# A change to a kernel

A Trainium2 kernel in raw Bass. Each change is traced through the code before it is run; then its result is given, and at the end why.

## The inputs

From the reference program:

~~~python
kernel_name = 'mk_xattn_ffn_d1_seqx_r4_7472c3'
~~~

The reference program's inputs, by name, type and shape:

~~~text
x: float32 [64, 128, 512]
ctx_2048: float32 [64, 128, 512]
L0_xattn_Wq: float32 [512, 2048]
L0_xattn_Wk: float32 [512, 512]
L0_xattn_Wv: float32 [512, 512]
L0_xattn_Wo: float32 [2048, 512]
L0_xattn_q_norm_w: float32 [128]
L0_xattn_k_norm_w: float32 [128]
L0_ffn_gate_w: float32 [12, 512]
L0_ffn_w1: float32 [12, 64, 512]
L0_ffn_w2: float32 [12, 512, 64]
L0_ffn_w3: float32 [12, 64, 512]
~~~

## The kernel

This version passes the check below. Parts that the changes do not touch are left out, as marked.

~~~python
from contextlib import ExitStack
import numpy as np
import concourse.bass as bass
from concourse import mybir
from concourse.alu_op_type import AluOpType as ALU
NB, SEQ, HID = 64, 128, 512
NH, NG, HD = 16, 4, 128
HPG = NH // NG
NC = HID // 128
NU = NB * NG
T = NB * SEQ
E, F = 12, 64
CAP = -(-T * 5 // (4 * E))
NT = -(-CAP // 128)
CP = NT * 128
STRIDE = 2 * CP
LIST1 = E * STRIDE
SPARE = LIST1 + E * CP
# ... lines 19 to 21 left out
def experts(nc, gt, w13, w2T, out):
    f32, i32 = mybir.dt.float32, mybir.dt.int32
    ACT = mybir.ActivationFunctionType
    wait, wait_apart, sem, pb, ident, ones_b, macc, xn2_d, table_d = (gt[k] for k in (
        "wait", "wait_apart", "sem", "pb", "ident", "ones_b", "macc", "xn2_d", "table_d"))
    with ExitStack() as ctx:
        def sb(name, shape, dt=f32):
            return ctx.enter_context(nc.sbuf_tensor(name, shape, dt))
        tot, first_n = sb("tot", [128, E]), sb("first_n", [128, E], i32)
        w13_s = [sb(f"w13_{i}", [128, NC, 2 * F]) for i in range(2)]
        w2_s = [sb(f"w2_{i}", [F, HID]) for i in range(2)]
        from_i = [sb(f"from_{i}", [128, NT, 2], i32) for i in range(2)]
        to_i = [sb(f"to_{i}", [128, NT, 2], i32) for i in range(2)]
        xg = [sb(f"xg_{i}", [128, NT, HID]) for i in range(2)]
        xgT = sb("xgT", [128, NC, CP])
        h3, g13, eg, hT = (sb(nm, [F, CP]) for nm in ("h3", "g13", "eg", "hT"))
        yb = [sb(f"yb_{i}", [128, NT, HID]) for i in range(2)]
        T_B, H_B, Y_B = [pb[0], pb[1], pb[6], pb[7]], pb[2:4], pb[4:6]
# ... lines 40 to 57 left out
        HALF = [(0, 512), (512, CP)]
        CNT = [(NT + 1) // 2, NT // 2]
        PAIRS = E // 2
        def join(eng, p):
            eng.wait_ge(s_n, 1)
            for e in range(p, E, 2):
                n = eng.value_load(first_n[0:1, e:e + 1], min_val=0, max_val=CAP)
                eng.dma_start(table_d[bass.ds(n + e * STRIDE, CP), :],
                              table_d[LIST1 + e * CP:LIST1 + (e + 1) * CP, :]).then_inc(d_join[p], 16)
        @block.sync
        def _(sp):
# ... lines 69 to 72 left out
            def entries(j, i):
                return table_d[bass.ds((2 * j + i) * STRIDE, CP), :].rearrange("(p t) o -> p t o", t=NT)
# ... lines 75 to 78 left out
            def ahead_3(j, i):
                n = (j + 1 + i, 1 - i)
                wait_apart(sp, (d_g[1 - i], 16 * NT * (j + i + 1)))
# ... lines 82 to 84 left out
            def ahead_2(j, i):
                wait_apart(sp, (w2_used[i], j + 1))
                load_w2(j + 1, i)
                wait_apart(sp, (d_add[i], 16 * NT * (j + 1)))
# ... lines 89 to 93 left out
            for p in range(2):
                sp.wait_ge(d_join[p], 16 * (E // 2))
            sp.dma_start(table_d[0:E * STRIDE, :].rearrange("(e s) o -> e s o", e=E)[:, CAP:CP, :],
                         table_d[SPARE + CAP:SPARE + CP, :][None, :, :].broadcast_to([E, CP - CAP, 2])
# ... lines 98 to 103 left out
            sp.wait_ge(d_g[0], 16 * NT)
# ... lines 105 to 115 left out
        def _(pool):
            def gather(j, i):
                wait_apart(pool, (d_from[i], 16 * j + 16), (xg_used[i], j))
                for t in range(NT):
                    nc.gpsimd.indirect_dma_start(
                        out=xg[i][:, t, :], out_offset=None, in_=xn2_d,
                        in_offset=bass.IndirectOffsetOnAxis(ap=from_i[i][:, t, 0:1], axis=0),
                        bounds_check=T - 1, oob_is_err=False).then_inc(d_g[i], 16)
            def scatter_add(j, i):
                e = 2 * j + i
                wait_apart(pool, (d_to[i], 16 * j + 16), (d_add[1 - i], 16 * NT * (j + i)))
                for t in range(NT):
# ... lines 128 to 144 left out
            for e in range(E - 4, E):
                scatter_add(e // 2, e % 2)
            for i in range(2):
                pool.wait_ge(d_add[i], 16 * NT * PAIRS)
        @block.tensor
        def _(pe):
            def transposes(j, i):
                e = 2 * j + i
                pe.wait_ge(d_g[i], 16 * NT * (j + 1))
                for t in range(NT):
                    wait(pe, ev_done, NT * e + max(0, t - 3))
                    for c in range(NC):
# ... lines 157 to 159 left out
            def up(j, i):
                e = 2 * j + i
                pe.wait_ge(tr_done, NT * (e + 1))
                pe.sem_inc(xg_used[i], 1)
                pe.wait_ge(d_w13[i], 16 * (j + 1))
                pe.wait_ge(ev_done, NT * (e + 1))
                for k, (lo, hi) in enumerate(HALF):
                    wait(pe, g_done, 2 * e)
                    for c in range(NC):
                        mm = nc.tensor.matmul(H_B[k][:, 0:hi - lo], w13_s[i][:, c, :], xgT[:, c, lo:hi],
                                              start=(c == 0), stop=(c == NC - 1))
                    mm.then_inc(h_done, 1)
            def down(j, i):
# ... lines 173 to 175 left out
                for t in range(NT):
# ... lines 177 to 180 left out
                pe.wait_ge(y_done[(NT - 1) % 2], CNT[(NT - 1) % 2] * (e + 1))
# ... lines 182 to 187 left out
            nc.tensor.matmul(pb[0][:, 0:2 * E], ones_b[:, :], macc[:, :], start=True, stop=True).then_inc(s_tot, 1)
# ... lines 189 to 197 left out
        def weigh_outputs(eng, scaled, p, j, i):
            e = 2 * j + i
            wait(eng, d_to[i], 16 * j + 16)
            wait(eng, d_add[i], 16 * NT * j)
            for n, t in enumerate(range(p, NT, 2)):
                eng.wait_ge(y_done[p], CNT[p] * e + n + 1)
                scaled(yb[i][:, t, :], Y_B[p][:, :], to_i[i][:, t, 1:2].bitcast(f32)).then_inc(yev_done[p], 1)
        @block.scalar
        def _(act):
            def first_half(j, i):
                e = 2 * j + i
                wait(act, h_done, 2 * e)
                for t in range(NT):
                    act.wait_ge(tr_done, NT * e + t + 1)
                    nc.scalar.copy(xgT[:, :, t * 128:(t + 1) * 128],
                                   T_B[t % 4][:, :].rearrange("p (c t) -> p c t", c=NC)).then_inc(ev_done, 1)
                wait(act, g_done, 2 * e)
                for k, (lo, hi) in enumerate(HALF):
                    act.wait_ge(h_done, 2 * e + k + 1)
                    nc.scalar.copy(h3[:, lo:hi], H_B[k][F:2 * F, 0:hi - lo]).then_inc(h3_done, 1)
# ... lines 218 to 234 left out
        def _(dve):
            def products(j, i):
                e = 2 * j + i
                wait(dve, hs_done, e)
                for k, (lo, hi) in enumerate(HALF):
                    dve.wait_ge(h3_done, 2 * e + k + 1)
                    nc.vector.tensor_tensor(g13[:, lo:hi], H_B[k][0:F, 0:hi - lo], h3[:, lo:hi],
# ... lines 242 to 258 left out
            nc.vector.tensor_scalar(tot[:, :], pb[0][:, 0:E], float(CAP), None, ALU.min).then_inc(s_min, 1)
# ... lines 260 to 270 left out
def build(nc, x, xT, cT, wq, wk, wv, wo, qw, kw, gateT, w13, w2T, out):
# ... lines 272 to 275 left out
    xn2_d = nc.dram_tensor("xn2_scratch", (T, HID), f32, kind="Internal").ap()
    table_d = nc.dram_tensor("token_table", (SPARE + CP, 2), i32, kind="Internal").ap()
    def wait(eng, sem, n, apart=False):
        if isinstance(n, int) and n <= 0:
            return
        if apart:
            wait_apart(eng, (sem, n))
        else:
            eng.wait_ge(sem, n)
    def wait_apart(eng, *pairs):
        with ExitStack() as regs:
            values = []
            for s, n in pairs:
                if not isinstance(n, int):
                    reg = regs.enter_context(eng.register(f"wait_{s.name}_{nc.next_id()}"))
                    eng.reg_add(reg, n, 0)
                    n = reg
                values.append((s, n))
            eng.wait_ge(s_const, 1)
            for s, n in values:
                if not (isinstance(n, int) and n <= 0):
                    eng.wait_ge(s, n)
    keep = ExitStack()
    with keep:
        def sem(name):
            return keep.enter_context(nc.semaphore(name))
        def psum(name):
            return keep.enter_context(nc.psum_tensor(name, [128, 512], f32))
        ident = keep.enter_context(nc.sbuf_tensor("ident", [128, 128], f32))
        ones_b = keep.enter_context(nc.sbuf_tensor("ones_b", [128, 128], bf16))
        macc = keep.enter_context(nc.sbuf_tensor("macc", [128, 2 * E], bf16))
        pb = [psum(f"pb{i}") for i in range(8)]
        s_table, s_const = sem("s_table_scattered"), sem("s_const")
        with ExitStack() as ctx:
            def sb(name, shape, dt=f32):
                return ctx.enter_context(nc.sbuf_tensor(name, shape, dt))
            wqp = [sb(f"wq_{p}", [128, NC, NH * HD], f32r) for p in ("hi", "lo")]
            wkvp = [sb(f"wkv_{p}", [128, 2, NC, NG * HD], f32r) for p in ("hi", "lo")]
            wop = [sb(f"wo_{p}", [128, NH, HID], f32r) for p in ("hi", "lo")]
            xp = [sb(f"x_{p}", [128, NC, 128], f32r) for p in ("hi", "lo")]
            cp = [sb(f"c_{p}", [128, NC, 128], f32r) for p in ("hi", "lo")]
            qp = [sb(f"q_{p}", [128, HPG, 128], f32r) for p in ("hi", "lo")]
            k_parts = sb("k_parts", [128, NG, 2, 128], f32r)
            kp = [k_parts[:, :, p, :] for p in range(2)]
            vp = [sb(f"v_{p}", [128, NG, HD], f32r) for p in ("hi", "lo")]
            ptp = [sb(f"pt_{p}", [128, HPG, 128], f32r) for p in ("hi", "lo")]
            otp = [sb(f"ot_{p}", [128, HPG, 128], f32r) for p in ("hi", "lo")]
            work = sb("work", [128, 8, 512])
            q_nat, probs, k_nat, xn2 = (work[:, i, :] for i in range(4))
            raw, x_stat, x_res = (work[:, i, :] for i in range(4, 7))
            junk = work[:, 7, :].rearrange("p (h t) -> p h t", h=4)
            xn2T = k_nat
            tri = sb("tri", [128, 128], bf16)
            gate = sb("gate", [128, NC, E])
            iota12 = sb("iota12", [128, E])
            mean_w = sb("mean_w", [128, 128])
            sentinel = sb("sentinel", [128, NT, 2], i32)
            small = sb("small", [128, 160])
            at = [0]
            def sm(n, dt=f32):
                v = small[:, at[0]:at[0] + n]
                at[0] += n
                return v if dt is f32 else v.bitcast(dt)
            smax, nmax, psums, rsums = sm(4), sm(4), sm(4), sm(4)
            q_ssq, q_ms, q_rms = sm(4), sm(4), sm(4)
            k_ssq, k_ms, k_rms = sm(4), sm(4), sm(4)
            neghalf = sm(4)
            bn_x, mv_x, eps_x = sm(6), sm(2), sm(1)
            bn_2, mv_2, ve_2, rstd_2 = sm(6), sm(2), sm(1), sm(1)
            wqk, qw_s, kw_s = sm(1), sm(1), sm(1)
            lg, top8, idx8, idxf = sm(E), sm(8), sm(8, u32), sm(2)
            mask = sm(E, bf16)
            posm, pos2, over = sm(2 * E), sm(2), sm(2)
            dst, tokf, entry = sm(2, i32), sm(1), sm(4, i32)
            entry_t = entry.rearrange("p (k o) -> p k o", k=2)
# ... lines 351 to 357 stand in the diff
            df_done, e10_done, den_done, w0_done, w1_done = (sem(n) for n in (
                "diff_done", "exp_diff_done", "den10_done", "w0_done", "w1_done"))
            w_mean, w_cent, w_hi, w_lo = sem("w_mean"), sem("w_centred"), sem("w_hi"), sem("w_lo")
            wqk_done = sem("wqk_done")
            c_hi, c_lo, x_hi, x_lo = sem("c_hi"), sem("c_lo"), sem("x_hi"), sem("x_lo")
            k_done, v_done, q_done = sem("k_done"), sem("v_done"), sem("q_done")
            k_cp, k_sq, k_m, k_r, k_sc, k_tr, k_hi, k_lo = (sem(n) for n in (
                "k_copied", "k_squared", "k_meansq", "k_rms", "k_scaled", "k_transposed", "k_hi", "k_lo"))
            v_hi, v_lo = sem("v_hi"), sem("v_lo")
            q_cp, q_sq, q_m, q_r, q_tr, q_hi, q_lo = (sem(n) for n in (
                "q_copied", "q_squared", "q_meansq", "q_rms", "q_transposed", "q_hi", "q_lo"))
            sc_half, s2_cp = sem("scores_half"), sem("scores_copied")
            sc_done, mx_done, nm_done, exp_done, rs_done, p_done = (sem(n) for n in (
                "scores_done", "max_done", "negmax_done", "exp_done", "rsum_done", "probs_done"))
            pt_done, pt_hi, pt_lo, ot_done, ot_hi, ot_lo = (sem(n) for n in (
                "pt_done", "pt_hi", "pt_lo", "ot_done", "ot_hi", "ot_lo"))
            wo_used, wo_done, x1_done, b2_done, mv2_done, ve2_done, r2_done, xn2_done = (sem(n) for n in (
                "wo_used", "wo_done", "x1_done", "bn2_done", "mv2_done", "ve2_done", "rstd2_done", "xn2_done"))
            bx_done, mvx_done, eps_done = sem("bnx_done"), sem("mvx_done"), sem("eps_done")
            xt_done, xt_cp, lg_done, lg_cp, t8, i8, ixf, mk = (sem(n) for n in (
                "xn2T_done", "xn2T_copied", "logits_done", "logits_copied", "top8_done", "idx8_done",
                "idxf_done", "mask_done"))
            pos_done, pm, p2, ov, ovb, d0, d1, dst_rdy, tok_i, tok_n, mac = (sem(n) for n in (
# ... lines 381 to 421 stand in the diff
                    sp.dma_start(raw_v, cT[b]).then_inc(d_c, 16)
                def load_x(b):
                    wait(sp, c_lo, b + 1)
                    sp.dma_start(raw_v, xT[b]).then_inc(d_x, 16)
                def load_stat(b):
                    wait(sp, bx_done, b)
                    sp.dma_start(x_stat, x[b]).then_inc(d_xs, 16)
                def load_res(b):
                    wait_apart(sp, (xn2_done, b), (d_x1, 16 * b))
                    sp.dma_start(x_res, x[b]).then_inc(d_xr, 16)
                def store_x1(b):
                    wait(sp, x1_done, b + 1)
                    sp.dma_start(out[bass.ds(b * 128, 128), :], x_res).then_inc(d_x1, 16)
# ... lines 435 to 443 stand in the diff
                        load_c(b + 1)
                        load_stat(b + 1)
                    if not first:
                        store_x1(b - 1)
                    if not last:
                        load_x(b + 1)
                    if not first:
                        store_xn2(b - 1)
                        load_res(b)
                body(0, first=True)
                body(1)
                with sp.Fori(2, NB - 1) as b:
                    body(b)
                body(NB - 1, last=True)
                store_x1(NB - 1)
                store_xn2(NB - 1)
                sp.wait_ge(d_x1, 16 * NB)
                sp.wait_ge(d_xn2, 16 * NB)
                sp.wait_ge(d_sent, 32)
# ... lines 463 to 475 stand in the diff
                    for c in range(NC):
                        for a, b_ in PARTS:
                            mm = nc.tensor.matmul(bank[:, :], lhs[a][:, c, :], rhs[b_][:, c, :],
# ... lines 479 to 493 stand in the diff
                    if g == 0:
                        wait(pe, k_cp, b + 1)
                    if g == 1:
                        wait(pe, k_lo, b + 1)
                    project(Q_B, xp, [w[:, :, g * 512:(g + 1) * 512] for w in wqp]).then_inc(q_done, 1)
                def transpose_q(b, g):
                    u = 4 * b + g
                    wait(pe, q_cp, u + 1)
                    wait(pe, q_lo, u)
                    for h in range(HPG):
                        tr = nc.tensor.transpose(QT_B[:, h * 128:(h + 1) * 128],
                                                 q_nat[:, h * 128:(h + 1) * 128], ident[:, :])
                    tr.then_inc(q_tr, 1)
                def transpose_k(b):
                    wait(pe, k_sc, b + 1)
                    wait(pe, q_cp, 4 * b + 1)
                    for g in range(NG):
# ... lines 511 to 513 left out
                def scores(b, g):
# ... lines 515 to 519 left out
                    for h in range(HPG):
                        bank, at_h = (S0_B, S1_B)[h // 2], 256 * (h % 2)
                        nc.tensor.matmul(bank[:, at_h:at_h + 256], qp[0][:, h, :], k_parts[:, g, :, :],
                                         start=True, stop=False)
                        mm = nc.tensor.matmul(bank[:, at_h:at_h + 128], qp[1][:, h, :], kp[0][:, g, :],
                                              start=False, stop=True)
                        if h == 1:
                            mm.then_inc(sc_half, 1)
                    mm.then_inc(sc_done, 1)
                def transpose_p(b, g):
                    u = 4 * b + g
                    wait(pe, p_done, u + 1)
                    wait(pe, pt_lo, u)
                    for h in range(HPG):
                        tr = nc.tensor.transpose(PT_B[:, h * 128:(h + 1) * 128],
                                                 probs[:, h * 128:(h + 1) * 128], ident[:, :])
                    tr.then_inc(pt_done, 1)
                def attend(b, g):
                    u = 4 * b + g
                    wait(pe, v_lo, b + 1)
                    wait(pe, pt_lo, u + 1)
                    wait(pe, ot_lo, u)
                    if g == 3:
                        wait(pe, pos_read_count, b)
                    for n, (a, b_) in enumerate(PARTS):
                        mm = nc.tensor.matmul(OT_B[:, :], vp[a][:, g, :], ptp[b_][:, :, :],
                                              start=(n == 0), stop=(n == 2))
# ... lines 547 to 552 stand in the diff
                            wait(pe, x1_done, b)
                    for n, (a, b_) in enumerate(PARTS):
                        mm = nc.tensor.matmul(WO_B[:, :], otp[a][:, h, :], wop[b_][:, g * HPG + h, :],
                                              start=(g == 0 and h == 0 and n == 0),
                                              stop=(g == NG - 1 and h == HPG - 1 and n == 2))
                    if h == HPG - 1:
                        mm.then_inc(wo_used, 1)
                def transpose_x(b, last=False):
                    wait(pe, xn2_done, b + 1)
                    if not last:
                        wait(pe, v_lo, b + 2)
                    for c in range(NC):
                        tr = nc.tensor.transpose(V_B[:, c * 128:(c + 1) * 128],
                                                 xn2[:, c * 128:(c + 1) * 128], ident[:, :])
                    tr.then_inc(xt_done, 1)
                def route(b):
                    wait(pe, xt_cp, b + 1)
                    for c in range(NC):
                        mm = nc.tensor.matmul(V_B[:, 0:E], xn2T[:, c * 128:(c + 1) * 128], gate[:, c, :],
                                              start=(c == 0), stop=(c == NC - 1))
                    mm.then_inc(lg_done, 1)
                def positions(b, last=False):
                    wait(pe, mk, b + 1)
                    wait(pe, mac, b + 1)
                    wait(pe, ot_lo, NU if last else 4 * b + 7)
                    nc.tensor.matmul(OT_B[:, 0:2 * E], tri[:, :], mask, start=True, stop=False)
# ... lines 579 to 589 stand in the diff
                def body(b, first=False, last=False):
                    for g in range(NG):
                        has_prev = not (first and g == 0)
                        has_next = not (last and g == NG - 1)
                        prev = (b, g - 1) if g else (b - 1, NG - 1)
                        nxt = (b, g + 1) if g < NG - 1 else (b + 1, 0)
                        scores(b, g)
                        if has_prev:
                            attend(*prev)
                        if g == 3 and not last:
                            keys(b + 1)
                            values(b + 1)
                        if has_next:
                            queries(*nxt)
                        if g == 2 and not first:
                            transpose_x(b - 1)
                        if has_prev:
# ... lines 607 to 614 left out
                        if g == 2 and not first:
                            route(b - 1)
                        if g == 3 and not first:
                            positions(b - 1)
                        if has_prev:
                            out_project(*prev, 2)
                            out_project(*prev, 3)
                body(0, first=True)
                body(1)
                with pe.Fori(2, NB - 1) as b:
                    body(b)
                body(NB - 1, last=True)
                attend(NB - 1, NG - 1)
                for h in range(HPG):
                    out_project(NB - 1, NG - 1, h)
                transpose_x(NB - 1, last=True)
                route(NB - 1)
# ... lines 632 to 643 stand in the diff
                    wait(act, v_done, b)
                    nc.scalar.copy(cp[0][:, :, :], raw_v).then_inc(c_hi, 1)
                def split_x(b):
                    wait(act, d_x, 16 * (b + 1))
                    wait(act, q_done, 4 * b)
                    nc.scalar.copy(xp[0][:, :, :], raw_v).then_inc(x_hi, 1)
                def copy_k(b):
                    wait(act, k_done, b + 1)
                    wait(act, k_tr, b)
                    wait(act, lg_done, b - 1)
                    nc.scalar.copy(k_nat, Q_B[:, :]).then_inc(k_cp, 1)
                def split_k(b):
                    wait(act, k_tr, b + 1)
                    wait(act, sc_done, 4 * b)
                    if isinstance(b, int) and b == 0:
                        act.wait_ge(wqk_done, 1)
                    nc.scalar.activation(kp[0], Q_B[:, :].rearrange("p (g t) -> p g t", g=NG),
                                         ACT.Copy, scale=wqk).then_inc(k_hi, 1)
                def split_v(b):
                    wait(act, v_done, b + 1)
                    wait(act, ot_done, 4 * b)
                    nc.scalar.copy(vp[0][:, :, :], V_B[:, :].rearrange("p (g t) -> p g t", g=NG)).then_inc(v_hi, 1)
                def copy_q(b, g):
# ... lines 667 to 670 left out
                    nc.scalar.copy(q_nat, Q_B[:, :]).then_inc(q_cp, 1)
                def split_q(b, g):
# ... lines 673 to 675 left out
                    nc.scalar.copy(qp[0][:, :, :], QT_B[:, :].rearrange("p (h t) -> p h t", h=HPG)).then_inc(q_hi, 1)
                def copy_s2(b, g):
                    u = 4 * b + g
                    wait(act, pt_done, u)
                    for k, done in enumerate((sc_half, sc_done)):
                        wait(act, done, u + 1)
                        nc.scalar.copy(probs[:, 256 * k:256 * k + 256].rearrange("p (h t) -> p h t", h=2),
                                       (S0_B, S1_B)[k][:, :].rearrange("p (h s t) -> p h s t", h=2, s=2)[:, :, 1, :]
                                       ).then_inc(s2_cp, 1)
                def exps(b, g):
                    u = 4 * b + g
                    wait(act, nm_done, u + 1)
                    for h in range(HPG):
# ... lines 689 to 691 left out
                    ex.then_inc(exp_done, 1)
                def split_p(b, g):
                    u = 4 * b + g
                    wait(act, pt_done, u + 1)
                    wait(act, ot_done, u)
                    nc.scalar.copy(ptp[0][:, :, :], PT_B[:, :].rearrange("p (h t) -> p h t", h=HPG)).then_inc(pt_hi, 1)
                def split_o(b, g):
                    u = 4 * b + g
                    wait(act, ot_done, u + 1)
                    wait(act, wo_used, u)
                    nc.scalar.copy(otp[0][:, :, :], OT_B[:, :].rearrange("p (h t) -> p h t", h=HPG)).then_inc(ot_hi, 1)
                def exp_diff(b):
                    wait(act, df_done, b + 1)
                    wait(act, w1_done, b)
                    nc.scalar.activation(e10, diff, ACT.Exp).then_inc(e10_done, 1)
                def copy_xt(b, keys_after=True):
                    wait(act, xt_done, b + 1)
# ... lines 709 to 717 stand in the diff
                split_q(0, 0)
                def body(b, first=False, last=False):
                    for g in range(NG):
                        prev = (b, g - 1) if g else (b - 1, NG - 1)
                        nxt = (b, g + 1) if g < NG - 1 else (b + 1, 0)
                        copy_s2(b, g)
                        if not (first and g == 0):
                            split_o(*prev)
                        exps(b, g)
                        if g == 3 and not last:
                            split_x(b + 1)
                            copy_k(b + 1)
                        if not (last and g == NG - 1):
                            copy_q(*nxt)
                        if g == 0:
                            split_v(b)
# ... lines 734 to 739 left out
                        if not (last and g == NG - 1):
                            split_q(*nxt)
                        split_p(b, g)
                        if g == 0 and not last:
                            split_c(b + 1)
                body(0, first=True)
                body(1)
                with act.Fori(2, NB - 1) as b:
                    body(b)
                body(NB - 1, last=True)
                split_o(NB - 1, NG - 1)
                copy_xt(NB - 1, keys_after=False)
                exp_diff(NB - 1)
            @block.vector
            def _(dve):
                def minus(part, whole):
                    return nc.vector.tensor_tensor(part[1], whole, part[0].bitcast(f32), ALU.subtract)
                nc.vector.memset(mean_w[:, :], 1.0 / HID).then_inc(s_mw, 1)
                nc.vector.memset(neghalf, -0.5)
                nc.vector.memset(macc[:, :], 0.0)
                nc.vector.memset(list_off[:, 0:1], 0.0)
# ... lines 761 to 775 stand in the diff
                def all3(parts):
                    return [p[:, :, :] for p in parts]
                def split_c(b):
                    wait(dve, c_hi, b + 1)
                    minus(all3(cp), raw_v).then_inc(c_lo, 1)
                def split_x(b):
                    wait(dve, x_hi, b + 1)
                    minus(all3(xp), raw_v).then_inc(x_lo, 1)
                def stats_x(b):
                    wait(dve, d_xs, 16 * (b + 1))
                    wait(dve, mvx_done, b)
                    nc.vector.bn_stats(bn_x, x_stat).then_inc(bx_done, 1)
                    wait(dve, bx_done, b + 1, apart=True)
                    wait(dve, eps_done, b)
                    nc.vector.bn_aggr(mv_x, bn_x).then_inc(mvx_done, 1)
                def square_k(b):
# ... lines 792 to 794 left out
                    for g in range(NG):
# ... lines 796 to 799 left out
                def scale_k(b):
                    wait(dve, k_r, b + 1)
                    kv = k_nat.rearrange("p (g t) -> p g t", g=NG)
                    nc.vector.tensor_tensor(kv, kv, k_rms[:, :, None].broadcast_to([128, NG, 128]),
                                            ALU.mult).then_inc(k_sc, 1)
                def split_k(b):
                    wait(dve, k_hi, b + 1)
                    nc.vector.scalar_tensor_tensor(out=kp[1], in0=view(Q_B), scalar=wqk,
                                                   in1=kp[0].bitcast(f32), op0=ALU.mult,
                                                   op1=ALU.subtract).then_inc(k_lo, 1)
# ... lines 810 to 812 left out
                def square_q(b, g):
# ... lines 814 to 818 left out
                    for h in range(HPG):
# ... lines 820 to 823 left out
                def split_q(b, g):
                    wait(dve, q_hi, 4 * b + g + 1)
                    minus(all3(qp), view(QT_B)).then_inc(q_lo, 1)
                def maxima(b, g):
                    u = 4 * b + g
                    wait(dve, nm_done, u)
                    for h in range(HPG):
                        bank, at_h = (S0_B, S1_B)[h // 2], 256 * (h % 2)
# ... lines 832 to 843 left out
                def normalise(b, g):
# ... lines 845 to 849 left out
                    pv = probs.rearrange("p (h t) -> p h t", h=HPG)
                    nc.vector.tensor_tensor(pv, pv, rsums[:, :, None].broadcast_to([128, HPG, 128]),
                                            ALU.mult).then_inc(p_done, 1)
                def split_p(b, g):
                    wait(dve, pt_hi, 4 * b + g + 1)
                    minus(all3(ptp), view(PT_B)).then_inc(pt_lo, 1)
# ... lines 856 to 869 left out
                def norm2(b):
# ... lines 871 to 873 left out
                    nc.vector.tensor_scalar(xn2, x_res, mv_2[:, 0:1], rstd_2, ALU.subtract,
                                            ALU.mult).then_inc(xn2_done, 1)
                def copy_logits(b):
                    wait(dve, lg_done, b + 1)
                    nc.vector.tensor_copy(lg, V_B[:, 0:E]).then_inc(lg_cp, 1)
                def choose(b):
# ... lines 880 to 886 left out
                    nc.vector.tensor_tensor(diff, top8[:, 1:2], top8[:, 0:1], ALU.subtract).then_inc(df_done, 1)
                    wait(dve, ixf, b + 1)
                    wait(dve, pos_done, b)
                    nc.vector.tensor_tensor(mask.rearrange("p (k e) -> p k e", k=2),
                                            iota12[:, None, :].broadcast_to([128, 2, E]),
                                            idxf[:, :, None].broadcast_to([128, 2, E]),
                                            ALU.is_equal).then_inc(mk, 1)
                def count(b):
                    wait(dve, pos_done, b + 1)
                    wait(dve, p2, b)
                    nc.vector.tensor_tensor(posm, OT_B[:, 0:2 * E], mask, ALU.mult).then_inc(pm, 1)
                    wait(dve, mac, b + 1)
                    nc.vector.tensor_tensor(macc[:, :], macc[:, :], mask, ALU.add).then_inc(mac, 1)
                def place(b):
# ... lines 901 to 907 left out
                    nc.vector.reciprocal(entry_t[:, 0, 1:2].bitcast(f32), den).then_inc(w0_done, 1)
                    wait(dve, p2, b + 1)
                    nc.vector.tensor_scalar(over, pos2, float(CAP), float(BIG), ALU.is_ge, ALU.mult).then_inc(ov, 1)
                    wait(dve, w0_done, b + 1)
                    nc.vector.tensor_tensor(entry_t[:, 1, 1:2].bitcast(f32), entry_t[:, 0, 1:2].bitcast(f32), e10,
                                            ALU.mult).then_inc(w1_done, 1)
                    wait(dve, ov, b + 1)
                    nc.vector.tensor_tensor(over, over, pos2, ALU.add).then_inc(ovb, 1)
                    wait(dve, tok_n, b)
                    nc.vector.tensor_copy(entry_t[:, :, 0], tokf.broadcast_to([128, 2])).then_inc(tok_i, 1)
                    wait(dve, ovb, b + 1)
                    nc.vector.scalar_tensor_tensor(out=over[:, 0:1], in0=idxf[:, 0:1], scalar=float(STRIDE),
                                                   in1=over[:, 0:1], op0=ALU.mult, op1=ALU.add)
                    nc.vector.scalar_tensor_tensor(out=over[:, 1:2], in0=idxf[:, 1:2], scalar=float(CP),
                                                   in1=over[:, 1:2], op0=ALU.mult, op1=ALU.add).then_inc(d0, 1)
                    wait(dve, tok_i, b + 1)
# ... lines 924 to 933 stand in the diff
                split_k(0)
                split_q(0, 0)
                def body(b, first=False, last=False):
                    early = isinstance(b, int) and b < 2
                    for g in range(NG):
                        prev = (b, g - 1) if g else (b - 1, NG - 1)
                        nxt = (b, g + 1) if g < NG - 1 else (b + 1, 0)
                        if g == 3 and not first:
                            copy_logits(b - 1)
                        maxima(b, g)
                        if not (first and g == 0):
                            split_o(*prev)
                        if g == 1 and not first:
                            residual(b - 1)
                        if g == 2 and not first:
                            norm2(b - 1)
# ... lines 950 to 954 left out
                        if g == 3 and not last:
                            split_x(b + 1)
                            square_k(b + 1)
                            stats_x(b + 1)
                            scale_k(b + 1)
                        if not (last and g == NG - 1):
# ... lines 961 to 965 left out
                        if not (last and g == NG - 1):
                            split_q(*nxt)
                        split_p(b, g)
                        if g == 0 and not last:
                            split_c(b + 1)
# ... lines 971 to 979 left out
                split_o(NB - 1, NG - 1)
# ... lines 981 to 989 left out
            def _(pool):
# ... lines 991 to 993 left out
                nc.gpsimd.iota(iota12[:, :], pattern=[[1, E]], base=0, channel_multiplier=0,
# ... lines 995 to 997 left out
                nc.gpsimd.memset(sentinel[:, :, 1], 0)
                nc.gpsimd.iota(sentinel[:, :, 0], pattern=[[1, NT]], base=T,
                               channel_multiplier=NT).then_inc(s_zero, 1)
# ... lines 1001 to 1003 left out
                nc.gpsimd.affine_select(out=tri[:, :], in_=tri[:, :], compare_op=ALU.is_gt, fill=0.0,
                                        base=0, pattern=[[1, 128]], channel_multiplier=-1).then_inc(s_const, 1)
# ... lines 1006 to 1015 left out
                def rms_q(b, g):
# ... lines 1017 to 1020 left out
                    nc.gpsimd.tensor_tensor(q_ms, q_ssq, eps_x.broadcast_to([128, HPG]), ALU.add).then_inc(q_m, 1)
# ... lines 1022 to 1030 left out
                def scatter(b):
                    wait_apart(pool, (dst_rdy, b + 1), (w1_done, b + 1))
                    for k in range(2):
                        nc.gpsimd.indirect_dma_start(
                            out=table_d, out_offset=bass.IndirectOffsetOnAxis(ap=dst[:, k:k + 1], axis=0),
# ... lines 1036 to 1038 left out
                pool.wait_ge(d_sent, 32)
# ... lines 1040 to 1042 left out
                def body(b, first=False, last=False):
                    early = isinstance(b, int) and b < 2
                    for g in range(NG):
                        nxt = (b, g + 1) if g < NG - 1 else (b + 1, 0)
# ... lines 1047 to 1049 left out
                        if not (last and g == NG - 1):
# ... lines 1051 to 1064 left out
        experts(nc, gt=dict(wait=wait, wait_apart=wait_apart, sem=sem, pb=pb, ident=ident, ones_b=ones_b,
                            macc=macc, xn2_d=xn2_d, table_d=table_d), w13=w13, w2T=w2T, out=out)
    return nc
def kernel(x, ctx_2048, L0_xattn_Wq, L0_xattn_Wk, L0_xattn_Wv, L0_xattn_Wo, L0_xattn_q_norm_w,
# ... lines 1069 to 1071 left out
    def by_width(a):
        a = np.asarray(a)
        return np.ascontiguousarray(a.reshape(NB, SEQ, NC, 128).transpose(0, 3, 2, 1))
    def pieces(a):
        return np.ascontiguousarray(a.reshape(NC, 128, -1).transpose(1, 0, 2))
    w1, w2, w3 = (np.asarray(a) for a in (L0_ffn_w1, L0_ffn_w2, L0_ffn_w3))
    w13 = np.concatenate([w1, w3], axis=1).transpose(0, 2, 1)
    w13 = np.ascontiguousarray(w13.reshape(E, NC, 128, 2 * F).transpose(0, 2, 1, 3))
    arrays = {
        "x": np.ascontiguousarray(x), "xT": by_width(x), "cT": by_width(ctx_2048),
        "wq": np.ascontiguousarray(L0_xattn_Wq), "wk": np.ascontiguousarray(L0_xattn_Wk),
        "wv": np.ascontiguousarray(L0_xattn_Wv), "wo": np.ascontiguousarray(L0_xattn_Wo),
        "qw": np.asarray(L0_xattn_q_norm_w).reshape(HD, 1), "kw": np.asarray(L0_xattn_k_norm_w).reshape(HD, 1),
        "gateT": pieces(np.asarray(L0_ffn_gate_w).T), "w13": w13,
# ... lines 1086 to 1088 left out
    aps = {n: nc.dram_tensor(n, a.shape, mybir.dt.from_np(a.dtype), kind="ExternalInput").ap()
           for n, a in arrays.items()}
    out = nc.dram_tensor("out", (T + CP, HID), mybir.dt.float32, kind="ExternalOutput").ap()
    build(nc, out=out, **aps)
    result = run_bass_kernel_spmd(nc, [arrays], core_ids=[0])
    return result.results[0]["out"][:T].reshape(NB, SEQ, HID)
~~~

## The check

Each version is built for the chip and then run in the instruction-level simulator with its race detector on. The run must end, and the outputs must be finite and agree with the reference within bounds. A version can fail by a data race, a semaphore race, a deadlock, NaN or inf, wrong values, a read of memory that it has not written, or a refusal by the build. The simulator fills memory that was never written with NaN and refuses most reads of bytes that still belong to an earlier tile.

## Change 1, to the kernel above

~~~diff
--- before.py
+++ after.py
@@ -351,7 +351,7 @@
             diff, e10, den = sm(1), sm(1), sm(1)
             list_off = sm(2)
             Q_B, V_B, S0_B, S1_B, PT_B, QT_B, OT_B, WO_B = pb
-            d_w = [sem("d_w_even"), sem("d_w_odd")]
+            d_w = [sem(f"d_w_stage{i}") for i in range(6)]
             d_small, d_c, d_x, d_xs, d_xr = sem("d_small"), sem("d_c"), sem("d_x"), sem("d_xs"), sem("d_xr")
             d_x1, d_xn2, d_sent = sem("d_x1_stored"), sem("d_xn2_stored"), sem("d_sentinel")
             s_mw, s_zero = sem("s_mw"), sem("s_zero")
@@ -381,41 +381,32 @@
                 "pos_done", "pos_masked", "pos_reduced", "over_done", "over_big", "dst_a", "dst_b",
                 "dst_ready", "token_ids", "token_next", "macc_done"))
             block = ctx.enter_context(nc.Block())
-            LOTS = [("k", 0), ("v", 0)] + [("q", n) for n in range(4)] + [("o", n) for n in range(4)]
+            LOTS = ([("k", n) for n in range(NG)] + [("v", n) for n in range(NG)] + [("q", n) for n in range(NH)]
+                    + [("o", n) for n in range(NH)])
             NLOT = len(LOTS)
-            QLOT = 2
+            V_IN, Q_IN = 2 * NG, 2 * NG
+            STAGES = (0, 1, 2, 3, 6, 7)
+            NST = len(STAGES)
+            def stage(l):
+                flat = work[:, STAGES[l % NST], :]
+                return flat if LOTS[l][0] == "o" else flat.rearrange("p (c n) -> p c n", c=NC)
             def lot_parts(l):
                 kind, n = LOTS[l]
-                if kind == "k":
-                    return [w[:, 0, :, :] for w in wkvp]
-                if kind == "v":
-                    return [w[:, 1, :, :] for w in wkvp]
+                cols = slice(n * 128, (n + 1) * 128)
+                if kind in "kv":
+                    return [w[:, "kv".index(kind), :, cols] for w in wkvp]
                 if kind == "q":
-                    return [w[:, :, n * 512:(n + 1) * 512] for w in wqp]
-                return [w[:, 4 * n:4 * n + 4, :] for w in wop]
-            def stage(l):
-                return work[:, 4 * (l % 2):4 * (l % 2) + 4, :]
+                    return [w[:, :, cols] for w in wqp]
+                return [w[:, n, :] for w in wop]
+            def lot_landed(eng, l):
+                eng.wait_ge(d_w[l % NST], 16 * (l // NST + 1))
+            def mean_cols(n):
+                return (S0_B, S1_B, PT_B, QT_B)[n % 4][:, 0:128]
             @block.sync
             def _(sp):
                 sp.dma_start(gate[:, :, :], gateT).then_inc(d_small, 16)
                 sp.dma_start(qw_s, qw).then_inc(d_small, 16)
                 sp.dma_start(kw_s, kw).then_inc(d_small, 16)
-                for l, (kind, n) in enumerate(LOTS):
-                    if l >= 2:
-                        sp.wait_ge(w_lo, l - 1)
-                    if kind in "kv":
-                        src = (wk if kind == "k" else wv).rearrange("(c p) n -> p c n", p=128)
-                    elif kind == "q":
-                        src = wq.rearrange("(c p) n -> p c n", p=128)[:, :, n * 512:(n + 1) * 512]
-                    else:
-                        src = wo.rearrange("(h p) n -> p h n", p=128)[:, 4 * n:4 * n + 4, :]
-                    sp.dma_start(stage(l), src).then_inc(d_w[l % 2], 16)
-                sp.wait_ge(s_const, 1)
-                sp.dma_start(table_d[LIST1:, :].rearrange("(e p t) o -> p e (t o)", p=128, t=NT),
-                             sentinel[:, :, :].rearrange("p t o -> p (t o)")[:, None, :].broadcast_to(
-                                 [128, E + 1, 2 * NT])).then_inc(d_sent, 16)
-                sp.dma_start(out[T:T + CP, :], x.rearrange("b t n -> (b t) n")[0:CP, :]).then_inc(d_sent, 16)
-                sp.wait_ge(w_lo, NLOT)
                 raw_v = raw.rearrange("p (c t) -> p c t", c=NC)
                 def load_c(b):
                     wait(sp, x_lo, b)
@@ -435,9 +426,26 @@
                 def store_xn2(b):
                     wait_apart(sp, (xn2_done, b + 1))
                     sp.dma_start(xn2_d[bass.ds(b * 128, 128), :], xn2).then_inc(d_xn2, 16)
-                load_c(0)
-                load_stat(0)
-                load_x(0)
+                wkv_v = [w.rearrange("(c p) n -> p c n", p=128) for w in (wk, wv)]
+                wq_v = wq.rearrange("(c p) n -> p c n", p=128)
+                for l, (kind, n) in enumerate(LOTS):
+                    if l == NG:
+                        load_c(0)
+                        load_stat(0)
+                    if l == Q_IN + NG:
+                        load_x(0)
+                    if l >= NST:
+                        sp.wait_ge(w_lo, l - NST + 1)
+                    cols = slice(n * 128, (n + 1) * 128)
+                    src = (wo[cols, :] if kind == "o" else wq_v[:, :, cols] if kind == "q"
+                           else wkv_v["kv".index(kind)][:, :, cols])
+                    sp.dma_start(stage(l), src).then_inc(d_w[l % NST], 16)
+                sp.wait_ge(s_const, 1)
+                sp.dma_start(table_d[LIST1:, :].rearrange("(e p t) o -> p e (t o)", p=128, t=NT),
+                             sentinel[:, :, :].rearrange("p t o -> p (t o)")[:, None, :].broadcast_to(
+                                 [128, E + 1, 2 * NT])).then_inc(d_sent, 16)
+                sp.dma_start(out[T:T + CP, :], x.rearrange("b t n -> (b t) n")[0:CP, :]).then_inc(d_sent, 16)
+                sp.wait_ge(w_lo, NLOT)
                 load_res(0)
                 def body(b, first=False, last=False):
                     if not last:
@@ -463,13 +471,14 @@
             @block.tensor
             def _(pe):
                 pe.wait_ge(s_mw, 1)
-                for n in range(4):
-                    l = QLOT + n
-                    pe.wait_ge(d_w[l % 2], 16 * (l // 2 + 1))
+                def mean(n):
+                    l = Q_IN + n
+                    lot_landed(pe, l)
+                    wait(pe, w_cent, n - 3)
                     for c in range(NC):
-                        last_mm = nc.tensor.matmul(pb[n][:, :], mean_w[:, :], stage(l)[:, c, :],
-                                                   start=(c == 0), stop=(c == NC - 1))
-                    last_mm.then_inc(w_mean, 1)
+                        mm = nc.tensor.matmul(mean_cols(n), mean_w[:, :], stage(l)[:, c, :],
+                                              start=(c == 0), stop=(c == NC - 1))
+                    mm.then_inc(w_mean, 1)
                 PARTS = ((0, 0), (0, 1), (1, 0))
                 def project(bank, lhs, rhs):
                     n = 0
@@ -479,15 +488,21 @@
                                                   start=(n == 0), stop=(n == 3 * NC - 1))
                             n += 1
                     return mm
+                def weights_in(b, n):
+                    if isinstance(b, int) and b == 0:
+                        pe.wait_ge(w_lo, n)
                 def keys(b):
+                    weights_in(b, NG)
                     wait(pe, c_lo, b + 1)
                     wait(pe, q_cp, 4 * b)
                     project(Q_B, cp, [w[:, 0, :, :] for w in wkvp]).then_inc(k_done, 1)
                 def values(b):
+                    weights_in(b, V_IN)
                     wait(pe, lg_cp, b - 1)
                     wait(pe, v_lo, b)
                     project(V_B, cp, [w[:, 1, :, :] for w in wkvp]).then_inc(v_done, 1)
                 def queries(b, g):
+                    weights_in(b, Q_IN + HPG * (g + 1))
                     if g == 0:
                         wait(pe, x_lo, b + 1)
                     wait(pe, q_cp, 4 * b + g)
@@ -547,6 +562,7 @@
                     mm.then_inc(ot_done, 1)
                 def out_project(b, g, h):
                     u = 4 * b + g
+                    weights_in(b, Q_IN + NH + HPG * g + h + 1)
                     if h == 0:
                         wait(pe, ot_lo, u + 1)
                         if g == 0:
@@ -579,11 +595,14 @@
                     nc.tensor.matmul(OT_B[:, 0:2 * E], ones_b[:, :], macc[:, :],
                                      start=False, stop=True).then_inc(pos_done, 1)
                 pos_read_count = pm
+                for n in range(NH):
+                    mean(n)
+                    if n == 3:
+                        keys(0)
+                    if n == 7:
+                        values(0)
                 pe.wait_ge(s_const, 1)
                 pe.wait_ge(d_small, 48)
-                pe.wait_ge(w_lo, NLOT)
-                keys(0)
-                values(0)
                 queries(0, 0)
                 transpose_k(0)
                 transpose_q(0, 0)
@@ -632,12 +651,6 @@
                 positions(NB - 1, last=True)
             @block.scalar
             def _(act):
-                for l, (kind, n) in enumerate(LOTS):
-                    if kind == "q":
-                        act.wait_ge(w_cent, l - QLOT + 1)
-                    else:
-                        act.wait_ge(d_w[l % 2], 16 * (l // 2 + 1))
-                    nc.scalar.copy(lot_parts(l)[0], stage(l)).then_inc(w_hi, 1)
                 raw_v = raw.rearrange("p (c t) -> p c t", c=NC)
                 def split_c(b):
                     wait(act, d_c, 16 * (b + 1))
@@ -709,9 +722,17 @@
                     if keys_after:
                         wait(act, k_tr, b + 2)
                     nc.scalar.copy(xn2T, V_B[:, :]).then_inc(xt_cp, 1)
+                for l, (kind, n) in enumerate(LOTS):
+                    if kind == "q":
+                        act.wait_ge(w_cent, n + 1)
+                    else:
+                        lot_landed(act, l)
+                    nc.scalar.copy(lot_parts(l)[0], stage(l)).then_inc(w_hi, 1)
+                    if l == V_IN - 1:
+                        split_c(0)
+                    if l == Q_IN + 2 * NG - 1:
+                        split_x(0)
                 act.wait_ge(w_lo, NLOT)
-                split_c(0)
-                split_x(0)
                 copy_k(0)
                 copy_q(0, 0)
                 split_k(0)
@@ -761,15 +782,6 @@
                 nc.vector.memset(list_off[:, 1:2], float(LIST1)).then_inc(mac, 1)
                 dve.wait_ge(d_small, 48)
                 nc.vector.tensor_tensor(wqk, qw_s, kw_s, ALU.mult).then_inc(wqk_done, 1)
-                for l, (kind, n) in enumerate(LOTS):
-                    if kind == "q":
-                        dve.wait_ge(w_mean, n + 1)
-                        nc.vector.tensor_tensor(stage(l), stage(l),
-                                                pb[n][:, None, :].broadcast_to([128, NC, 512]),
-                                                ALU.subtract).then_inc(w_cent, 1)
-                    dve.wait_ge(w_hi, l + 1)
-                    hi, lo = lot_parts(l)
-                    nc.vector.tensor_tensor(lo, stage(l), hi.bitcast(f32), ALU.subtract).then_inc(w_lo, 1)
                 raw_v = raw.rearrange("p (c t) -> p c t", c=NC)
                 def view(bank, n=4):
                     return bank[:, :].rearrange("p (h t) -> p h t", h=n)
@@ -924,10 +936,20 @@
                     nc.vector.tensor_scalar(tokf, tokf, 128.0, None, ALU.add).then_inc(tok_n, 1)
                     wait(dve, d0, b + 1)
                     nc.vector.tensor_tensor(dst, over, list_off, ALU.add).then_inc(dst_rdy, 1)
+                for l, (kind, n) in enumerate(LOTS):
+                    if kind == "q":
+                        dve.wait_ge(w_mean, n + 1)
+                        nc.vector.tensor_tensor(stage(l), stage(l), mean_cols(n)[:, None, :].broadcast_to([128, NC, 128]),
+                                                ALU.subtract).then_inc(w_cent, 1)
+                    dve.wait_ge(w_hi, l + 1)
+                    hi, lo = lot_parts(l)
+                    nc.vector.tensor_tensor(lo, stage(l), hi.bitcast(f32), ALU.subtract).then_inc(w_lo, 1)
+                    if l == V_IN - 1:
+                        split_c(0)
+                    if l == Q_IN + 2 * NG - 1:
+                        split_x(0)
+                        stats_x(0)
                 dve.wait_ge(s_const, 1)
-                split_c(0)
-                split_x(0)
-                stats_x(0)
                 square_k(0)
                 square_q(0, 0)
                 scale_k(0)
~~~

### Trace

**Step 1. The hunks, in order.**
- `d_w`: two semaphores become six.
- `LOTS`: 10 lots become 40 (k 0-3, v 4-7, q 8-23, o 24-39). `STAGES = (0, 1, 2, 3, 6, 7)` picks 512-wide rows of `work`. `lot_parts`, `lot_landed` and `mean_cols` are new or rewritten.
- SP: the weight loop moves after the load helpers. `load_c(0)` and `load_stat(0)` come before lot 4, `load_x(0)` before lot 12.
- PE: `mean(n)` for 16 lots in banks 2-5, `weights_in`, early `keys(0)` and `values(0)`. The PE wait `w_lo >= NLOT` is removed.
- `out_project` and `queries` gain weight waits.
- ACT: the loop moves, with `split_c(0)` after lot 7 and `split_x(0)` after lot 15.
- DVE: the same, plus `stats_x(0)` after lot 15.

**Step 2. Do stages collide with early activation loads?** `raw` is row 4, `x_stat` row 5. Stages use rows 0, 1, 2, 3, 6 and 7. Rows 4 and 5 are absent, so `load_c(0)`, `load_stat(0)` and `load_x(0)` touch no stage. `x_res` is row 6, but `load_res(0)` follows `sp.wait_ge(w_lo, NLOT)`. `q_nat`, `probs` and `k_nat` are first written on ACT after `act.wait_ge(w_lo, NLOT)`. `junk` (row 7) belongs to squaring code that follows the DVE loop in the printed order; its body is left out.

**Step 3. Shapes.** For k, v and q a stage is `[128, 4, 128]`. The source `wkv_v[..][:, :, cols]` is `[128, 4, 128]`, as are `w[:, 0, :, cols]` and `w[:, :, cols]`. For o the stage is `[128, 512]`, `wo[cols, :]` is `[128, 512]` and `w[:, n, :]` is `[128, 512]`. The mean broadcasts from `[128, 1, 128]` to `[128, NC, 128]`. It is taken per column over all 512 rows, so narrowing to 128 columns gives the same numbers.

**Step 4. Stage reuse and `d_w` values.** Lot 6 reuses slot 0 after `w_lo >= 1`, lot 20 reuses slot 2 after `w_lo >= 15` (lot 14 finished), lot 39 reuses slot 3 after `w_lo >= 34` (lot 33 finished). Does `w_lo` cover the other readers? The low part waits for `w_hi >= l + 1`, which covers ACT. For q lots `dve.wait_ge(w_mean, n + 1)` covers PE. The landing waits are 16 for lots 0-5, 32 for 6-11, 64 for lot 20 and 112 for lot 39. Only one DMA per `d_w` semaphore is in flight, which follows the advice in the Trainium skill's page "DMA: Bandwidth & Descriptors" of one semaphore per in-flight slot.

**Step 5. Is the in-place centring ordered?** PE reads the stage and increments `w_mean`; DVE then subtracts and increments `w_cent`; ACT waits for `w_cent >= n + 1` before copying. DVE reads the centred stage after `w_hi`, itself later than `w_cent`, so the same-engine read after write also has a semaphore chain.

**Step 6. Mean banks.** Banks are S0, S1, PT, QT by `n % 4`. `mean(4)` overwrites S0 after `w_cent >= 1`, the read of n=0. `mean(9)` overwrites S1 after `w_cent >= 6`, the read of n=5. `mean(15)` overwrites QT after `w_cent >= 12`, the read of n=11. `keys(0)` uses bank 0 and `values(0)` bank 1, so neither meets a DVE bank read. Each chain begins with `start=(c == 0)`, which clears the written-bits.

**Step 7. Circular wait among SP, PE, ACT and DVE?** Lots 0-7 need only SP, ACT and DVE. Lots 8-11 are issued at `w_lo` 3 to 6. ACT does lot 7, then `split_c(0)` with `d_c >= 16`, which SP issued before lot 4. DVE does `split_c(0)`, giving `c_lo = 1`. SP passes `load_x(0)` before lot 12. PE runs `mean(0)` to `mean(3)` with no positive `w_cent` wait; `keys(0)` needs `w_lo >= 4` and `c_lo >= 1`, both independent of later means.
`mean(7)` needs lot 15, issued at `w_lo >= 10`, so lots 8 and 9 done; their means precede. `values(0)` needs `w_lo >= 8`. ACT after lot 15 runs `split_x(0)`, fed by `d_x`; DVE then gets `x_hi`. ACT's lot 16 needs `w_cent >= 9`, produced after DVE's `stats_x(0)`. `mean(15)` needs lot 23, issued at `w_lo >= 18`, so lots 16 and 17 suffice for that issue; its wait for `w_cent >= 12` needs the centring of lot 19, whose mean precedes. The o lots need no PE. The order unwinds.

**Step 8. The hidden wait in `stats_x(0)`.** It calls `wait(dve, bx_done, b + 1, apart=True)`, which first does `eng.wait_ge(s_const, 1)`. This now falls inside the weight loop. Could Pool need a later lot before `affine_select(...).then_inc(s_const, 1)`? The visible work before it is iota and memset; lines 991-993, 995-997 and 1001-1003 are left out. Nothing printed ties it to a weight lot. Pool's `pool.wait_ge(d_sent, 32)` comes after it.

**Step 9. Reuse of `raw`.** `load_x(0)` waits for `c_lo >= 1`. The DVE subtraction waited for `c_hi`, so both readers are finished. `load_c(1)` waits for `x_lo >= 1`, the mirror case.

**Step 10. What replaces PE's removed wait?** `keys(0)` needs k lots 0-3: `w_lo >= 4`. `values(0)` needs lots to 7: 8. `queries(0, g)` asks for `8 + 4(g + 1)`: 12, 16, 20, 24, exactly the q lots of its four heads. `out_project(0, 0, 0)` asks 25 and `(0, 3, 3)` asks 40; the latter runs in `body(1)` but still with b = 0. Is Q_B overwritten by `queries(0, 0)` before K is copied? `if g == 0: wait(pe, k_cp, b + 1)` prevents it, and `copy_k(0)` follows ACT's wait for all 40 lots. That same chain orders the last `mean_cols` reads before `transpose_q(0, 0)`, which waits for `q_cp >= 1`. The head of `scores` is left out.

**Step 11. Concurrent column writes.** ACT may write the high part of lot 1 while DVE reads the high part of lot 0. They are columns 128:256 and 0:128 of each 512-wide row, interleaved but byte-disjoint. `keys(0)` waits for `c_lo`, after lots 0-7, so it sees no writer in `wkvp`.

**Step 12. Names, space, operands.** Nothing grows in SBUF. Four semaphores are added; the printed lists are well under the Trainium skill's 256 per NeuronCore ("Trainium Architecture — The Big Picture"), though some declarations are left out. `weights_in`, `split_c`, `split_x`, `stats_x` and `mean_cols` are all defined before their calls. PE's first read of `mean_w` still follows `s_mw`; `ident` is used after `s_const`.

**Step 13. Weighing.** No fault is found in the printed lines. The riskiest new access is the early `keys(0)` read of `cp` and `wkvp`, closed by `weights_in(b, NG)` with `wait(pe, c_lo, b + 1)`. The remaining risk is the unseen Pool prologue behind `s_const` and the interleaved column writes. The forecast is a pass.

Verdict before the run: it passes the check (chance of passing: 88 in 100).

### Result

The version passed the check.

## Why change 1 passed

A near version failed with a data race:

~~~text
PsumBankConflict: PSUM bank conflict (core 0): DVE READ(pb2) and the earlier PE WRITE(pb2) both use PSUM bank 2, partitions 0-31, and nothing orders them: the earlier instruction is PE instruction #12 and engine DVE is only synchronized with PE instructions through #4.
Prior Instruction I-244 :  PE Matmult out=[dt.float32@pb2_set+256:[[512, 128], [1, 128]]] in=[dt.float32@work_set+3456:[[4096, 128], [1, 128]], dt.float32@mean_w_set:[[128, 128], [1, 128]]] start_tensor_calc=False stop_tensor_calc=True tile_size=(128, 128) tile_position=(0, 0)  update:S[w_mean]++1
[cut]
~~~

From that version to this one:

~~~diff
--- before.py
+++ after.py
@@ -402,5 +402,5 @@
                 eng.wait_ge(d_w[l % NST], 16 * (l // NST + 1))
             def mean_cols(n):
-                return (S0_B, S1_B, PT_B, QT_B)[n // 4][:, (n % 4) * 128:(n % 4 + 1) * 128]
+                return (S0_B, S1_B, PT_B, QT_B)[n % 4][:, 0:128]
             @block.sync
             def _(sp):
@@ -475,4 +475,5 @@
                     l = Q_IN + n
                     lot_landed(pe, l)
+                    wait(pe, w_cent, n - 3)
                     for c in range(NC):
                         mm = nc.tensor.matmul(mean_cols(n), mean_w[:, :], stage(l)[:, c, :],
~~~

The weak point is the prologue, where PE computes column means while DVE reads earlier ones from PSUM. In the near version `mean_cols` used `n // 4`, so means 0 to 3 shared `S0_B` (pb2) in disjoint columns, and no wait on `w_cent` held `mean(n)` back; it waited only for its lot to land.

The message's PE matmul writes `pb2_set+256` from `work_set+3456`, which is row 6, piece c=3: stage of lot 10, `mean(2)`, PE instruction #12. DVE was synchronized only through #4, the end of `mean(0)`, so the read is likely the centring of n=0.

The rule comes from the message (bank 2, partitions 0-31, nothing ordered) and agrees with the Trainium skill's PSUM page: a conflict is per bank and quadrant, not per byte.

Here `n % 4` gives four consecutive means four banks. Reuse of a bank is held by `wait(pe, w_cent, n - 3)`: `mean(4)` needs `w_cent >= 1`, the increment on DVE's read of n=0, and `mean(15)` needs 12, the read of n=11. The other direction is held by `dve.wait_ge(w_mean, n + 1)`. `keys(0)` and `values(0)` write pb0 and pb1. The wait does not deadlock: of PE's means, centring n=0 needs only `mean(0)`. Either edit alone was not run.

On a chip. No chip run of this version is shown, and a pass in the simulator leaves that open.

The trace in hindsight. The forecast was right. Step 6 decided it: it lists the bank for `n % 4`, the `w_cent` values 1, 6 and 12 for n = 4, 9 and 15, and the reads they cover. The recounts hold. Step 13 ranked the early `keys(0)` read as riskiest; the near run puts the exposed place at the mean banks, which step 6 had already closed. Steps 2, 8, 10 and 12 touch left-out lines: the `junk` writer, Pool's prologue before `s_const`, the head of `scores` and some semaphore declarations. The clean run settles the step 8 doubt about a hang and, for the simulator, the byte-disjoint column writes of step 11.

To carry over. When a prologue is pipelined so that PE fills PSUM while DVE drains it, check order by bank and quadrant rather than by columns, and match each reuse of a bank to a wait that covers its last read.
